# A change to a kernel

A Trainium2 kernel in Tile for eight cores. Each change is traced through the code before it is run; then its result is given, and at the end why.

## The inputs

From the reference program:

~~~python
kernel_name = 'mk_conv_seq_d2_conv_nchw256_12f591'
~~~

The reference program's inputs, by name, type and shape, before any split over the cores:

~~~text
x: bfloat16 [32, 256, 56, 56]
L0_conv_u: bfloat16 [256, 256]
L0_conv_clampVal: bfloat16 [256]
L1_conv_w_conv1: bfloat16 [256, 256]
L1_conv_g1: bfloat16 [256]
L1_conv_b1: bfloat16 [256]
L1_conv_w_dr: bfloat16 [128, 256]
L1_conv_b_dr: bfloat16 [128]
L1_conv_g_dr: bfloat16 [128]
L1_conv_be_dr: bfloat16 [128]
L1_conv_g_row: bfloat16 [128]
L1_conv_be_row: bfloat16 [128]
L1_conv_w_row: bfloat16 [128, 4, 128]
L1_conv_b_row: bfloat16 [512]
L1_conv_w_fc: bfloat16 [256, 512]
L1_conv_b_fc: bfloat16 [256]
~~~

## The kernel

This version passes the check below.

~~~python
from concourse import bass, mybir
from concourse.libnrt import PhysicalAddress, get_dma_mask_from_physical, logical_to_physical_core_id
from concourse.masks import make_identity
AF = mybir.ActivationFunctionType
OP = mybir.AluOpType
AX = mybir.AxisListType
F32 = mybir.dt.float32
BF = mybir.dt.bfloat16
F16 = mybir.dt.float16
NB = 4
HW = 3136
CH = 448
NTOK = 32 * HW
BN = 1.0 / (1.0 + 1e-5) ** 0.5
GROUPS = [(0, 2), (2, 2), (4, 2), (6, 1)]
SEG = HW // 8
TT = 98
STAGES = [(0, s, 2) for s in range(0, 8, 2)] + [(b, s, 4) for b in range(1, NB) for s in (0, 4)]
O1S = 1.0 / 16
DS = 1.0 / 128
SMIN = 2.0 ** -7
ACT_X = [(2, 1)]
DVE_RUNS = [(0, 0, 0), (0, 1, 1), (1, 0, 1), (1, 1, 1), (3, 0, 1)]
P1_ORDER = (
    "R000 R010 M000 R001 R011 M010 E000 M011 E010 R002 R012 M001 E011 M012 E001 D010 M002 E012 M013 E002 "
    "R10- D000 S000 A010 E013 M003 S010 R11- E003 D011 A000 S001 T1010 M100 T2010 D001 A011 M101 E100 "
    "T1000 M110 E101 T1011 M111 A001 D100 R20- E110 M102 T2001 E111 M112 T1001 U0 R21- M103 E102 D110 "
    "S111 E112 S011 M113 E103 U1 S200 A100 E113 U2 R30- M200 D101 A110 T1100 M201 E200 D111 M210 T2100 "
    "A101 E201 M211 T1110 U3 A111 D200 M213 T2110 E210 S110 E211 T1101 M202 E213 T1111 D210 M212 A200 "
    "R31- E202 M203 S101 T1200 E203 U4 M302 E212 D201 T2200 A210 M300 E302 D211 M301 A201 T1210 E300 M310 "
    "U5 T2210 E301 M311 A211 D300 T1201 M303 E310 S201 T2201 E311 S100 T1211 A300 D310 M312 T2211 E303 "
    "M313 E312 T1300 S300 E313 D301 S310 A310 T2300 S301 T1310 D311 A301 S311 Z0 T2310 D312 Z1 A311 T1301 "
    "P A312 T1311 T2311 T1312 T2312 "
)
def input_shard_spec():
    return {"x": (None, None, ("core_a", "core_b", "hbm"), None)}
def kernel(tc, ins, outs):
    nc = tc.nc
    out = outs[0]
    xv = ins["x"].rearrange("(b s) (h p) r c -> b h p s (r c)", s=8, p=128)
    ov = out.rearrange("(b s) (h p) (k r) c -> b k p h s (r c)", s=8, p=128, k=8)
    def col2(v):
        return v.rearrange("(h p) -> p h", p=128)
    with (
        tc.sbuf_pool(name="const", bufs=1) as cp,
        tc.sbuf_pool(name="big", bufs=1) as bp,
        tc.sbuf_pool(name="xp", bufs=4) as xp,
    ):
        mine1 = cp.tile([128, 7], F32, name="mine1")
        ev1 = cp.tile([128, 8, 7], F32, name="ev1")
        mine2 = cp.tile([128, 2], F32, name="mine2")
        ev2 = cp.tile([128, 8, 2], F32, name="ev2")
        p_sb = bp.tile([128, 2, NB, HW], F32, name="p_sb")
        q_sb = bp.tile([128, 2, NB, HW], F16, name="q_sb")
        land = p_sb[:].rearrange("p a b c -> p (a b c)").bitcast(BF).rearrange("p (s h c) -> p s h c", h=2, c=HW)
        qf = q_sb[:].rearrange("p a b c -> p (a b c)").bitcast(F32)
        junk = [qf[:, 0:896], qf[:, 896:1792]]
        yv = q_sb[:].bitcast(BF)
        u_sb = cp.tile([128, 2, 256], BF, name="u_sb")
        nc.scalar.dma_start(out=u_sb[:], in_=ins["L0_conv_u"].rearrange("(t p) o -> p t o", p=128))
        warm = cp.tile([128, 1], F32, name="warm")
        nc.vector.memset(warm[:], 0.0)
        nc.scalar.activation(out=warm[:], in_=warm[:], func=AF.Sigmoid)
        setup = tc.sbuf_pool(name="setup", bufs=1)
        sp = setup.__enter__()
        w1_sb = sp.tile([128, 2, 256], BF, name="w1_sb")
        wdr_sb = sp.tile([128, 256], BF, name="wdr_sb")
        wrow_sb = sp.tile([128, 4, 128], BF, name="wrow_sb")
        wfc_sb = sp.tile([128, 2, 128, 4], BF, name="wfc_sb")
        vecs = sp.tile([128, 16], BF, name="vecs")
        rows = sp.tile([128, 3, 128], BF, name="rows")
        g1b = sp.tile([128, 256], BF, name="g1b")
        idb = cp.tile([128, 128], BF, name="idb")
        idh = cp.tile([128, 128], F16, name="idh")
        make_identity(nc, idb[:])
        nc.gpsimd.tensor_copy(out=idh[:], in_=idb[:])
        idf = sp.tile([128, 128], F32, name="idf")
        def split3(dst, src, tmp):
            nc.vector.tensor_copy(out=dst[:, :, 0], in_=src)
            nc.vector.tensor_tensor(out=tmp, in0=src, in1=dst[:, :, 0], op=OP.subtract)
            nc.vector.tensor_copy(out=dst[:, :, 1], in_=tmp)
            nc.vector.tensor_tensor(out=dst[:, :, 2], in0=tmp, in1=dst[:, :, 1], op=OP.subtract)
        def load_rows(q):
            for i, key in enumerate(("L1_conv_b_dr", "L1_conv_g_dr", "L1_conv_be_dr")):
                q.dma_start(out=rows[:, i, :], in_=ins[key][:].unsqueeze(0).to_broadcast([128, 128]))
            q.dma_start(out=g1b[:], in_=ins["L1_conv_g1"][:].unsqueeze(0).to_broadcast([128, 256]))
        def load_weights(q):
            with nc.allow_non_contiguous_dma("small vectors"):
                for key, c0, n in (("L0_conv_clampVal", 0, 2), ("L1_conv_g1", 2, 2), ("L1_conv_b1", 4, 2),
                                   ("L1_conv_g_dr", 6, 1), ("L1_conv_g_row", 7, 1), ("L1_conv_be_row", 8, 1),
                                   ("L1_conv_b_fc", 9, 2), ("L1_conv_b_row", 11, 4)):
                    v = ins[key]
                    q.dma_start(out=vecs[:, c0:c0 + n], in_=col2(v) if n == 2 else v.rearrange("(p j) -> p j", p=128))
            q.dma_start(out=w1_sb[:], in_=ins["L1_conv_w_conv1"].rearrange("(t p) o -> p t o", p=128))
            q.dma_start(out=wdr_sb[:], in_=ins["L1_conv_w_dr"][:, :])
            q.dma_start(out=wrow_sb[:], in_=ins["L1_conv_w_row"][:, :, :])
            q.dma_start(out=wfc_sb[:], in_=ins["L1_conv_w_fc"].rearrange("(t p) (c j) -> p t c j", p=128, j=4))
        pay = [cp.tile([128, 5, n], F32, name=f"pay{k}") for k, (_, _, n) in enumerate(STAGES)]
        evg = [cp.tile([128, 8, 5, n], F32, name=f"evg{k}") for k, (_, _, n) in enumerate(STAGES)]
        with tc.collective(replica_groups=[list(range(8))], shared_outs=[ev1[:], ev2[:], p_sb[:]] + [e[:] for e in evg],
                           sems=32 + len(STAGES)) as cc:
            s_ag1, s_ag2 = cc.sems[:2]
            s_cr = cc.sems[2:4]
            s_arr = [cc.sems[4 + 7 * i:11 + 7 * i] for i in range(4)]
            s_g = cc.sems[32:]
            in_order = {mybir.EngineType.PE, mybir.EngineType.Activation, mybir.EngineType.DVE, mybir.EngineType.Pool}
            ms = tc.manual_schedule(engines=in_order)
            ms.__enter__()
            ssum = cp.tile([128, 2, 8], F32, name="ssum")
            mx = cp.tile([128, 2, 2, 16], F32, name="mx")
            nc.vector.memset(mx[:], -3.0e38)
            nc.vector.memset(ssum[:], 0.0)
            pone_cm = tc.psum_pool(name="pone", bufs=1)
            pone = pone_cm.__enter__()
            ps1_cm = tc.psum_pool(name="ps1", bufs=3)
            ps1 = ps1_cm.__enter__()
            racc = [pone.tile([128, 512], F32, name=f"qacc{m}") for m in range(2)]
            xt = {}
            XH = [(0, 1176), (1176, 1960), (1960, HW)]
            xq = q_sb[:].rearrange("p a b c -> p (a b c)").bitcast(BF).rearrange("p (s c) -> p s c", c=HW)
            for i, (b, h) in enumerate((b, h) for b in range(NB) for h in range(2)):
                xt[b, h] = xp.tile([128, HW], BF, name="xt")[:] if i < 4 else xq[:, i]
                if i >= 2:
                    nc.sync.dma_start(out=xt[b, h].rearrange("p (s c) -> p s c", c=SEG), in_=xv[b, h])
                if i == 1:
                    for c1, c2 in XH:
                        for k in range(2):
                            nc.sync.dma_start(out=xt[0, k][:, c1:c2].rearrange("p (s c) -> p s c", c=SEG), in_=xv[0, k][:, c1 // SEG:c2 // SEG])
            load_rows(nc.sync)
            load_weights(nc.sync)
            def relu_x(b, h, part):
                c1, c2 = (0, HW) if part is None else XH[part]
                v = xt[b, h][:, c1:c2]
                if (b, h) in ACT_X:
                    i = [t for t in ACT_X if t[1] == h].index((b, h))
                    i = 1 + 3 * i + (part or 0)
                    nc.scalar.activation(out=v, in_=v, func=AF.Relu, accum_out=ssum[:, h, i:i + 1])
                else:
                    nc.vector.tensor_scalar(out=v, in0=v, scalar1=0.0, scalar2=None, op0=OP.max)
            def keep_warm(pool, name, n):
                ps = pool.tile([128, 512], F32, name=name)
                for _ in range(n):
                    nc.tensor.matmul(ps[:], idb[:], u_sb[:].rearrange("p a b -> p (a b)"), start=True, stop=True)
            nd = [0]
            slots = {}
            def slot(kind, m):
                i = slots.get((kind, m), 0)
                slots[(kind, m)] = i + 1
                return mx[:, kind, m, i:i + 1]
            ps_of, d_of = {}, {}
            def mms(b, m, gi):
                c0, n = GROUPS[gi]
                ps = ps_of[b, m, gi] = ps1.tile([128, 2, 512], F32, name="ps")
                for j in range(n):
                    for k in range(2):
                        nc.tensor.matmul(
                            ps[:, j, :CH], u_sb[:, k, m * 128:(m + 1) * 128],
                            xt[b, k][:, (c0 + j) * CH:(c0 + j + 1) * CH],
                            start=(k == 0), stop=(k == 1))
            def evac(b, m, gi):
                c0, n = GROUPS[gi]
                ps = ps_of.pop((b, m, gi))
                dst = p_sb[:, m, b, c0 * CH:(c0 + n) * CH].rearrange("p (j c) -> p j c", c=CH)
                if (b, m, gi // 2) in DVE_RUNS:
                    nc.vector.tensor_scalar(out=dst, in0=ps[:, :n, :CH], scalar1=0.0, scalar2=None, op0=OP.add, op1=OP.max,
                                            accum_out=slot(0, m))
                else:
                    nc.scalar.copy(out=dst, in_=ps[:, :n, :CH])
            def run_of(b, m, ri):
                r0, w = ([(0, 896), (1792, 448), (2688, 224)] if (b, m) == (NB - 1, 1) else [(0, 896), (1792, 672)])[ri]
                return r0, w, p_sb[:, m, b, r0:r0 + w], p_sb[:, m, b, r0 + w:r0 + 2 * w]
            def diff(b, m, ri):
                r0, w, pa, pb_ = run_of(b, m, ri)
                d = d_of[b, m, ri] = qf[:, 896 * (2 + nd[0] % 5):][:, 0:w]
                nd[0] += 1
                nc.gpsimd.tensor_tensor(out=d, in0=pb_, in1=pa, op=OP.subtract)
            def relu_d(b, m, ri):
                d = d_of[b, m, ri]
                nc.scalar.activation(out=d, in_=d, func=AF.Relu)
            def run_min(b, m, ri):
                r0, w, pa, pb_ = run_of(b, m, ri)
                nc.vector.tensor_tensor_reduce(out=junk[0][:, 0:w], in0=d_of[b, m, ri], in1=pb_, scale=1.0, scalar=-3.0e38,
                                               op0=OP.subtract, op1=OP.max, accum_out=slot(1, m))
            def run_max(b, m, ri):
                r0, w, pa, pb_ = run_of(b, m, ri)
                nc.vector.tensor_tensor_reduce(out=junk[1][:, 0:w], in0=pa, in1=d_of[b, m, ri], scale=1.0, scalar=-3.0e38,
                                               op0=OP.add, op1=OP.max, accum_out=slot(0, m))
            pe_x = {h: [(b, h) for b in range(NB) if (b, h) not in ACT_X] for h in range(2)}
            sums = {h: [t for t in P1_ORDER.split() if t[0] == "S" and t[2] == str(h)] for h in range(2)}
            def sum_x(b, h, part):
                tok = f"S{b}{h}{part}"
                js = range(4) if part == 0 else range(4, 7)
                for j in js:
                    nc.tensor.matmul(racc[h][:, :CH], idb[:], xt[b, h][:, j * CH:(j + 1) * CH],
                                     start=(tok == sums[h][0] and j == js[0]), stop=(tok == sums[h][-1] and j == js[-1]))
            srow_ = sp.tile([128, 128], F32, name="srow_")
            s1b = sp.tile([128, 256], F32, name="s1b")
            bd = cp.tile([128, 128], F32, name="bd")
            vf = cp.tile([128, 16], F32, name="vf")
            b1c = vf[:, 4:6]
            berow = vf[:, 8:9]
            brow = vf[:, 11:15]
            cv4 = cp.tile([128, 2, 2], F32, name="cv4")
            ncv4 = cp.tile([128, 2, 2], F32, name="ncv4")
            c1024 = cp.tile([128, 2], F32, name="c1024")
            def small(i):
                if i == 0:
                    nc.gpsimd.tensor_scalar(out=srow_[:], in0=rows[:, 1], scalar1=BN, scalar2=None, op0=OP.mult)
                elif i == 1:
                    nc.gpsimd.tensor_scalar(out=s1b[:], in0=g1b[:], scalar1=BN * O1S, scalar2=None, op0=OP.mult)
                elif i == 2:
                    nc.gpsimd.tensor_tensor(out=bd[:], in0=rows[:, 0], in1=srow_[:], op=OP.mult)
                elif i == 3:
                    nc.gpsimd.tensor_tensor(out=bd[:], in0=bd[:], in1=rows[:, 2], op=OP.add)
                elif i == 4:
                    nc.gpsimd.tensor_scalar(out=bd[:], in0=bd[:], scalar1=-DS, scalar2=None, op0=OP.mult)
                else:
                    nc.gpsimd.tensor_copy(out=vf[:, 0:15], in_=vecs[:, 0:15])
                    for j in range(2):
                        nc.gpsimd.tensor_copy(out=cv4[:, j], in_=vecs[:, 0:2])
                    nc.gpsimd.tensor_scalar(out=ncv4[:], in0=cv4[:], scalar1=-1.0, scalar2=None, op0=OP.mult)
                    nc.gpsimd.memset(c1024[:], 1024.0)
                    nc.gpsimd.tensor_copy(out=idf[:], in_=idb[:])
            qj = cp.tile([128, CH], BF, name="qj")
            def sum_out(h):
                nc.scalar.activation(out=qj[:], in_=racc[h][:, :CH], func=AF.Identity, accum_out=ssum[:, h, 0:1])
            tmp2 = cp.tile([128, 2], F32, name="tmp2")
            mloc = cp.tile([128, 2], F32, name="mloc")
            mp = mine1[:, 4:7].bitcast(BF).rearrange("p (h i) -> p h i", i=3)
            def mean_parts():
                nc.gpsimd.tensor_tensor(out=ssum[:, :, 4:8], in0=ssum[:, :, 4:8], in1=ssum[:, :, 0:4], op=OP.add)
                nc.gpsimd.tensor_tensor(out=ssum[:, :, 6:8], in0=ssum[:, :, 6:8], in1=ssum[:, :, 4:6], op=OP.add)
                nc.gpsimd.tensor_tensor(out=mloc[:], in0=ssum[:, :, 6], in1=ssum[:, :, 7], op=OP.add)
                nc.gpsimd.tensor_scalar(out=mloc[:], in0=mloc[:], scalar1=1.0 / NTOK, scalar2=None, op0=OP.mult)
                nc.gpsimd.tensor_copy(out=mp[:, :, 0], in_=mloc[:])
                nc.gpsimd.tensor_tensor(out=tmp2[:], in0=mloc[:], in1=mp[:, :, 0], op=OP.subtract)
                nc.gpsimd.tensor_copy(out=mp[:, :, 1], in_=tmp2[:])
                nc.gpsimd.tensor_tensor(out=mp[:, :, 2], in0=tmp2[:], in1=mp[:, :, 1], op=OP.subtract)
            wz = p_sb[:, 1, NB - 1, 0:256].bitcast(BF)
            nc.vector.memset(wz, 0.0)
            ps = ps1.tile([128, 2, 512], F32, name="ps")
            for _ in range(7):
                nc.tensor.matmul(ps[:, 0, :], wz[:, 0:128], wz, start=True, stop=True)
            steps = {"R": relu_x, "M": mms, "E": evac, "D": diff, "A": relu_d, "T1": run_min, "T2": run_max, "S": sum_x,
                     "U": small, "Z": sum_out, "P": mean_parts}
            for tok in P1_ORDER.split():
                kind = tok[:2] if tok[0] == "T" else tok[0]
                steps[kind](*[None if c == "-" else int(c) for c in tok[len(kind):]])
            S_row = sp.tile([128, 128], F32, name="S_row")
            S_inv = sp.tile([128, 128], F32, name="S_inv")
            nc.vector.tensor_reduce(out=mine1[:, 0:4], in_=mx[:].rearrange("p a b c -> p (a b) c"), axis=AX.X, op=OP.max)
            inc1 = cc.remote_dma_broadcast_einops(ev1[:], mine1[:], remote_sem=s_ag1, repeat="R p f -> S p R f")
            nc.vector.scalar_tensor_tensor(out=S_row[:], in0=srow_[:], scalar=-1.0, in1=srow_[:], op0=OP.mult, op1=OP.max)
            nc.vector.tensor_scalar(out=S_row[:], in0=S_row[:], scalar1=SMIN, scalar2=None, op0=OP.max)
            nc.vector.reciprocal(out=S_inv[:], in_=S_row[:])
            ps1_cm.__exit__(None, None, None)
            psml_cm = tc.psum_pool(name="psml", bufs=2)
            psml = psml_cm.__enter__()
            pbig_cm = tc.psum_pool(name="pbig", bufs=4)
            pbig = pbig_cm.__enter__()
            uT = sp.tile([128, 2, 256], BF, name="uT")
            for ct in range(2):
                pt = psml.tile([128, 256], BF, name="psm")
                for ot in range(2):
                    nc.tensor.transpose(pt[:, ot * 128:(ot + 1) * 128], u_sb[:, ot, ct * 128:(ct + 1) * 128], idb[:])
                nc.scalar.copy(out=uT[:, ct], in_=pt[:])
            w1T = sp.tile([128, 2, 256], BF, name="w1T")
            for ot in range(2):
                pt = psml.tile([128, 256], BF, name="psm")
                for t in range(2):
                    nc.tensor.transpose(pt[:, t * 128:(t + 1) * 128], w1_sb[:, t, ot * 128:(ot + 1) * 128], idb[:])
                nc.scalar.copy(out=w1T[:, ot], in_=pt[:])
            A0 = sp.tile([128, 2, 256], F32, name="A0")
            for ct in range(2):
                pt = psml.tile([128, 256], F32, name="psm")
                for ot in range(2):
                    nc.tensor.matmul(pt[:], u_sb[:, ot, ct * 128:(ct + 1) * 128], w1T[:, ot], start=(ot == 0), stop=(ot == 1))
                nc.scalar.copy(out=A0[:, ct], in_=pt[:])
            wdT = sp.tile([128, 2, 128], BF, name="wdT")
            pt = psml.tile([128, 256], BF, name="psm")
            for t in range(2):
                nc.tensor.transpose(pt[:, t * 128:(t + 1) * 128], wdr_sb[:, t * 128:(t + 1) * 128], idb[:])
            nc.scalar.copy(out=wdT[:].rearrange("p t j -> p (t j)"), in_=pt[:])
            wfT = cp.tile([128, 4, 256], BF, name="wfT")
            def fc_weights(js):
                for j in js:
                    pt = psml.tile([128, 256], BF, name="psm")
                    for t in range(2):
                        nc.tensor.transpose(pt[:, t * 128:(t + 1) * 128], wfc_sb[:, t, :, j], idb[:])
                    nc.scalar.copy(out=wfT[:, j], in_=pt[:])
            s1c = cp.tile([128, 2], F32, name="s1c")
            nc.gpsimd.tensor_scalar(out=s1c[:], in0=vf[:, 2:4], scalar1=BN * O1S, scalar2=None, op0=OP.mult)
            nc.gpsimd.tensor_scalar(out=b1c, in0=b1c, scalar1=O1S, scalar2=None, op0=OP.mult)
            gm = sp.tile([128, 2], F32, name="gm")
            nc.gpsimd.tensor_scalar(out=gm[:, 0:1], in0=vf[:, 6:7], scalar1=BN, scalar2=None, op0=OP.mult)
            nc.vector.scalar_tensor_tensor(out=gm[:, 0:1], in0=gm[:, 0:1], scalar=-1.0, in1=gm[:, 0:1], op0=OP.mult, op1=OP.max)
            nc.vector.tensor_scalar(out=gm[:, 0:1], in0=gm[:, 0:1], scalar1=SMIN, scalar2=None, op0=OP.max)
            nc.vector.scalar_tensor_tensor(out=gm[:, 1:2], in0=vf[:, 7:8], scalar=BN / (HW * DS * DS), in1=gm[:, 0:1], op0=OP.mult, op1=OP.mult)
            sg = sp.tile([128, 128], F32, name="sg")
            wdrT = cp.tile([128, 2, 128], F16, name="wdrT")
            dTs = [cp.tile([TT, 4, 132], F16, name=f"dT{i}") for i in range(3)]
            wrp = cp.tile([128, 4, 128], F32, name="wrp")
            zb = cp.tile([128, 2], F32, name="zb")
            for dT in dTs:
                nc.gpsimd.memset(dT[:, :, 128:129], 1.0)
            fc_weights(range(4))
            rsum = sp.tile([128, 4], F32, name="rsum")
            for j in range(4):
                nc.scalar.activation(out=qj[:, 0:128], in_=wrow_sb[:, j], func=AF.Identity, accum_out=rsum[:, j:j + 1])
            keep_warm(psml, "psm", 4)
            cc.wait_inc(s_ag1, inc1, acquire=[ev1[:]])
            parts = ev1[:, :, 4:7].bitcast(BF).rearrange("p r (h i) -> p r h i", i=3)
            off = psml.tile([128, 2, 32], F32, name="psm")
            for m in range(2):
                for k in range(2):
                    nc.tensor.matmul(off[:, m, 0:24].rearrange("p (r i) -> p r i", i=3), u_sb[:, k, m * 128:(m + 1) * 128],
                                     parts[:, :, k, :], start=(k == 0), stop=(k == 1))
            keep_warm(psml, "psm", 8)
            gM = cp.tile([128, 4], F32, name="gM")
            nc.vector.tensor_reduce(out=gM[:], in_=ev1[:].rearrange("p r f -> p f r")[:, 0:4], axis=AX.X, op=OP.max)
            offs = cp.tile([128, 2], F32, name="offs")
            nc.vector.tensor_reduce(out=offs[:], in_=off[:, :, 0:24], axis=AX.X, op=OP.add)
            dm = cp.tile([128, 2, 2], F32, name="dm")
            nc.vector.tensor_tensor(out=dm[:, 0], in0=gM[:, 0:2], in1=offs[:], op=OP.subtract)
            nc.vector.tensor_tensor(out=dm[:, 1], in0=gM[:, 2:4], in1=offs[:], op=OP.add)
            nc.vector.tensor_tensor(out=dm[:], in0=dm[:], in1=cv4[:], op=OP.min)
            nc.vector.tensor_tensor(out=dm[:], in0=dm[:], in1=ncv4[:], op=OP.max)
            rng = cp.tile([128, 2], F32, name="rng")
            nc.vector.tensor_tensor(out=rng[:], in0=dm[:, 0], in1=dm[:, 1], op=OP.add)
            nc.vector.scalar_tensor_tensor(out=rng[:], in0=rng[:], scalar=0.0, in1=rng[:], op0=OP.is_equal, op1=OP.add)
            inv = cp.tile([128, 2], F32, name="inv")
            scl = cp.tile([128, 2], F32, name="scl")
            nc.vector.tensor_scalar(out=inv[:], in0=rng[:], scalar1=1.0 / 255.0, scalar2=None, op0=OP.mult)
            nc.vector.reciprocal(out=scl[:], in_=inv[:])
            qb = cp.tile([128, 2], F32, name="qb")
            nc.vector.tensor_tensor(out=qb[:], in0=dm[:, 1], in1=offs[:], op=OP.subtract)
            nc.vector.tensor_tensor(out=qb[:], in0=qb[:], in1=scl[:], op=OP.mult)
            nc.vector.tensor_tensor(out=qb[:], in0=qb[:], in1=c1024[:], op=OP.add)
            rb = sp.tile([128, 4], F32, name="rb")
            rbt = sp.tile([128, 4], F32, name="rbt")
            rbs = sp.tile([128, 4, 3], BF, name="rbs")
            def logit_constants():
                nc.gpsimd.tensor_scalar(out=rb[:], in0=rsum[:], scalar1=berow, scalar2=None, op0=OP.mult)
                nc.gpsimd.tensor_tensor(out=rb[:], in0=rb[:], in1=brow, op=OP.add)
                nc.gpsimd.tensor_copy(out=rbs[:, :, 0], in_=rb[:])
                nc.gpsimd.tensor_tensor(out=rbt[:], in0=rb[:], in1=rbs[:, :, 0], op=OP.subtract)
                nc.gpsimd.tensor_copy(out=rbs[:, :, 1], in_=rbt[:])
                nc.gpsimd.tensor_tensor(out=rbs[:, :, 2], in0=rbt[:], in1=rbs[:, :, 1], op=OP.subtract)
            qacc = [pone.tile([128, 512], F32, name=f"qacc{m}") for m in range(2)]
            mq3 = cp.tile([128, 1], F32, name="mq3")
            qj2 = xp.tile([128, HW], BF, name="xt")[:]
            def clip(v):
                nc.vector.tensor_scalar(out=v, in0=v, scalar1=1024.0, scalar2=1279.0, op0=OP.max, op1=OP.min)
            def clip_sum(b, m):
                dst = q_sb[:, m, b]
                if (b, m) == (0, 0):
                    clip(dst[:, 5 * CH:])
                    clip(dst[:, 0:3 * CH])
                    clip(dst[:, 3 * CH:5 * CH])
                    order = (5, 6, 0, 1, 2, 3, 4)
                else:
                    clip(dst)
                    order = range(7)
                if (b, m) != ACT_Q:
                    for i, j in enumerate(order):
                        nc.tensor.matmul(qacc[m][:, :CH], idh[:], dst[:, j * CH:(j + 1) * CH],
                                         start=(b == 0 and i == 0), stop=(b == NB - 1 and i == 6))
            ACT_Q = (2, 0)
            last = None
            for b in range(NB):
                for m in range(2):
                    s_, b_ = scl[:, m:m + 1], qb[:, m:m + 1]
                    src, dst = p_sb[:, m, b], q_sb[:, m, b]
                    c1, c2 = (3 * CH, 5 * CH) if b == 0 and m == 0 else (1120, 2464)
                    nc.scalar.activation(out=dst[:, 0:c1], in_=src[:, 0:c1], func=AF.Identity, scale=s_, bias=b_)
                    nc.gpsimd.tensor_scalar(out=dst[:, c1:c2], in0=src[:, c1:c2], scalar1=s_, scalar2=b_, op0=OP.mult, op1=OP.add)
                    nc.vector.tensor_scalar(out=dst[:, c2:], in0=src[:, c2:], scalar1=s_, scalar2=b_, op0=OP.mult, op1=OP.add)
                    if last:
                        clip_sum(*last)
                    last = (b, m)
            clip_sum(*last)
            nc.scalar.activation(out=qj2, in_=q_sb[:, ACT_Q[1], ACT_Q[0]], func=AF.Identity, accum_out=mq3[:])
            nc.gpsimd.tensor_tensor(out=bd[:], in0=bd[:], in1=S_inv[:], op=OP.mult)
            nc.gpsimd.tensor_tensor(out=sg[:], in0=srow_[:], in1=S_inv[:], op=OP.mult)
            nc.gpsimd.tensor_scalar(out=sg[:], in0=sg[:], scalar1=DS / O1S, scalar2=None, op0=OP.mult)
            nc.gpsimd.tensor_tensor(out=wdrT[:], in0=wdT[:], in1=sg[:].unsqueeze(1).to_broadcast([128, 2, 128]), op=OP.mult)
            us = cp.tile([128, 2, 256], BF, name="us")
            Af = A0
            Ag = cp.tile([128, 2, 256], F16, name="Ag")
            for ct in range(2):
                nc.vector.scalar_tensor_tensor(out=Af[:, ct], in0=A0[:, ct], scalar=inv[:, ct:ct + 1], in1=s1b[:], op0=OP.mult, op1=OP.mult)
            nc.vector.tensor_copy(out=Ag[:], in_=Af[:])
            for ct in range(2):
                nc.vector.tensor_scalar(out=us[:, ct], in0=uT[:, ct], scalar1=inv[:, ct:ct + 1], scalar2=None, op0=OP.mult)
            mq = cp.tile([128, 2], F32, name="mq")
            nc.scalar.activation(out=qj[:], in_=qacc[0][:, :CH], func=AF.Identity, accum_out=mq[:, 0:1])
            nc.vector.tensor_reduce(out=mq[:, 1:2], in_=qacc[1][:, :CH], axis=AX.X, op=OP.add)
            nc.vector.tensor_tensor(out=mq[:, 0:1], in0=mq[:, 0:1], in1=mq3[:], op=OP.add)
            m2 = mine2[:].bitcast(F16).rearrange("p (h i) -> p h i", i=2)
            nc.vector.tensor_scalar(out=m2[:, :, 0], in0=mq[:], scalar1=1.0 / NTOK, scalar2=None, op0=OP.mult)
            nc.vector.scalar_tensor_tensor(out=m2[:, :, 1], in0=mq[:], scalar=1.0 / NTOK, in1=m2[:, :, 0], op0=OP.mult, op1=OP.subtract)
            inc2 = cc.remote_dma_broadcast_einops(ev2[:], mine2[:], remote_sem=s_ag2, repeat="R p f -> S p R f")
            nc.gpsimd.tensor_scalar(out=wrp[:], in0=wrow_sb[:], scalar1=gm[:, 1:2], scalar2=None, op0=OP.mult)
            nc.gpsimd.tensor_tensor(out=wrp[:], in0=wrp[:], in1=S_row[:].unsqueeze(1).to_broadcast([128, 4, 128]), op=OP.mult)
            logit_constants()
            pw = psml.tile([128, 2, 32], F32, name="psm")
            for t in range(2):
                for k in range(2):
                    nc.tensor.matmul(pw[:, t, 0:24].rearrange("p (r i) -> p r i", i=3), w1T[:, k, t * 128:(t + 1) * 128],
                                     parts[:, :, k, :], start=(k == 0), stop=(k == 1))
            mnv = cp.tile([128, 2], F32, name="mnv")
            nc.vector.tensor_reduce(out=mnv[:], in_=parts.rearrange("p r h i -> p h r i"), axis=AX.XY, op=OP.add)
            ob0 = cp.tile([128, 2], F32, name="ob0")
            nc.vector.tensor_reduce(out=ob0[:], in_=pw[:, :, 0:24], axis=AX.X, op=OP.add)
            nc.vector.tensor_tensor(out=ob0[:], in0=ob0[:], in1=s1c[:], op=OP.mult)
            nc.vector.tensor_tensor(out=ob0[:], in0=ob0[:], in1=b1c, op=OP.add)
            ob = cp.tile([128, 2], F32, name="ob")
            yb = cp.tile([128, 2], F32, name="yb")
            pbs = cp.tile([128, 4], F32, name="pbs")
            def conv1_chunk(b, t, seg):
                ps = pbig.tile([128, 512], F32, name="ps")
                for k in range(2):
                    nc.tensor.matmul(ps[:, :SEG], Ag[:, k, t * 128:(t + 1) * 128], q_sb[:, k, b, seg * SEG:(seg + 1) * SEG],
                                     start=(k == 0), stop=(k == 1))
                return ps
            def y_chunk(b, t, seg):
                ps = pbig.tile([128, 512], F32, name="ps")
                for k in range(2):
                    nc.tensor.matmul(ps[:, :SEG], us[:, k, t * 128:(t + 1) * 128], q_sb[:, k, b, seg * SEG:(seg + 1) * SEG],
                                     start=(k == 0), stop=(k == 1))
                return ps
            early = {(i, t): conv1_chunk(0, t, i) for i in range(2) for t in range(2)}
            keep_warm(psml, "psm", 4)
            cc.wait_inc(s_ag2, inc2, acquire=[ev2[:]])
            parts2 = ev2[:].bitcast(F16).rearrange("p r (h i) -> p r h i", i=2)
            pb = psml.tile([128, 4, 32], F32, name="psm")
            for i, wt in enumerate((Ag, us)):
                for t in range(2):
                    for k in range(2):
                        nc.tensor.matmul(pb[:, 2 * i + t, 0:16].rearrange("p (r i) -> p r i", i=2), wt[:, k, t * 128:(t + 1) * 128],
                                         parts2[:, :, k, :], start=(k == 0), stop=(k == 1))
            nc.vector.tensor_reduce(out=pbs[:], in_=pb[:, :, 0:16], axis=AX.X, op=OP.add)
            nc.vector.tensor_tensor(out=ob[:], in0=ob0[:], in1=pbs[:, 0:2], op=OP.subtract)
            wk_cm = tc.sbuf_pool(name="wk", bufs=2)
            wk = wk_cm.__enter__()
            prod = wfc_sb[:, 0].rearrange("p c j -> p (c j)").rearrange("p (j c) -> p j c", j=4)
            wrT = cp.tile([128, 4, 128], F32, name="wrT")
            o1s, ninc, atts = {}, {}, {}
            nseg = [0]
            def front(k):
                b, s0, n = STAGES[k]
                if b not in o1s:
                    o1s[b] = [xp.tile([128, HW], BF, name="xt")[:].bitcast(F16) for _ in range(2)]
                for seg in range(s0, s0 + n):
                    for t in range(2):
                        ps = early[seg, t] if k == 0 else conv1_chunk(b, t, seg)
                        dst = o1s[b][t][:, seg * SEG:(seg + 1) * SEG]
                        if k > 0 or t == 0:
                            nc.scalar.activation(out=dst, in_=ps[:, :SEG], func=AF.Relu, bias=ob[:, t:t + 1])
                        else:
                            nc.vector.tensor_scalar(out=dst, in0=ps[:, :SEG], scalar1=ob[:, t:t + 1], scalar2=0.0, op0=OP.add, op1=OP.max)
            def cov(k, i, dT):
                G = pone.tile([128, 512], F32, name=f"qacc{nseg[0] % 2}")
                nseg[0] += 1
                for a in range(4):
                    nc.tensor.matmul(G[:, 0:129], dT[:, a, 0:128], dT[:, a, 0:129], start=(a == 0), stop=(a == 3))
                nc.scalar.copy(out=pay[k][:, 4, i:i + 1], in_=G[:, 128:129])
                for j in range(4):
                    nc.vector.tensor_tensor_reduce(out=prod[:, j], in0=wrp[:, j], in1=G[:, 0:128], scale=1.0, scalar=0.0, op0=OP.mult,
                                                   op1=OP.add, accum_out=pay[k][:, j, i:i + 1])
            def mid(k):
                b, s0, n = STAGES[k]
                last = None
                for i, seg in enumerate(range(s0, s0 + n)):
                    pd = psml.tile([TT, 4, 128], F32, name="psm")
                    for a in range(4):
                        t0 = seg * SEG + a * TT
                        for h in range(2):
                            nc.tensor.matmul(pd[:, a], o1s[b][h][:, t0:t0 + TT], wdrT[:, h], start=(h == 0), stop=(h == 1))
                    dT = dTs[(b * 8 + seg) % 3]
                    nc.vector.tensor_tensor(out=dT[:, :, 0:128], in0=pd[:], in1=bd[0:TT].unsqueeze(1).to_broadcast([TT, 4, 128]), op=OP.max)
                    if last:
                        cov(k, *last)
                    last = (i, dT)
                    yield
                cov(k, *last)
                yield
            def exchange(k):
                if k < len(STAGES):
                    ninc[k] = cc.remote_dma_broadcast_einops(evg[k][:], pay[k][:], remote_sem=s_g[k], repeat="R p j s -> S p R j s")
            def logits(k):
                b, s0, n = STAGES[k]
                if k == 0:
                    keep_warm(psml, "psm", 4)
                cc.wait_inc(s_g[k], ninc[k], acquire=[evg[k][:]])
                sums = wk.tile([128, 5, 4], F32, name="sums")[:, :, :n]
                nc.vector.tensor_reduce(out=sums, in_=evg[k][:].rearrange("p r j s -> p j s r"), axis=AX.X, op=OP.add)
                t4 = psml.tile([128, 4, 4], F32, name="psm")[:, :, :n]
                for j in range(4):
                    nc.tensor.matmul(t4[:, j], wrT[:, j], sums[:, 4], start=True, stop=True)
                yield
                r4 = wk.tile([128, 4, 4], F32, name="r4")[:, :, :n]
                nc.vector.tensor_tensor(out=r4, in0=t4, in1=sums[:, 4:5].to_broadcast([128, 4, n]), op=OP.mult)
                nc.vector.tensor_tensor(out=r4, in0=r4, in1=sums[:, 0:4], op=OP.add)
                if k == 0:
                    keep_warm(psml, "psm", 3)
                rr = wk.tile([128, 2, 4, 4], BF, name="rr")[:, :, :, :n]
                nc.vector.tensor_copy(out=rr[:, 0], in_=r4)
                nc.vector.tensor_tensor(out=rr[:, 1], in0=r4, in1=rr[:, 0], op=OP.subtract)
                z = psml.tile([128, 2, 4], F32, name="psm")[:, :, :n]
                att = wk.tile([128, 2, 4], F32, name="att")[:, :, :n]
                attb = wk.tile([128, 2, 4], F32, name="attb")[:, :, :n]
                for t in range(2):
                    for i in range(2):
                        for j in range(4):
                            nc.tensor.matmul(z[:, t], wfT[:, j, t * 128:(t + 1) * 128], rr[:, i, j],
                                             start=(i == 0 and j == 0), stop=(i == 1 and j == 3))
                yield
                for t in range(2):
                    nc.scalar.activation(out=att[:, t], in_=z[:, t], func=AF.Sigmoid, bias=zb[:, t:t + 1])
                nc.vector.tensor_tensor(out=attb, in0=att, in1=yb[:].unsqueeze(2).to_broadcast([128, 2, n]), op=OP.mult)
                atts[k] = att, attb
                yield
            def scaled(k):
                b, s0, n = STAGES[k]
                att, attb = atts[k]
                for i, seg in enumerate(range(s0, s0 + n)):
                    pss = [y_chunk(b, t, seg) for t in range(2)]
                    for t in range(2):
                        dst = yv[:, t, b, seg * SEG:(seg + 1) * SEG]
                        src = pss[t][:, :SEG]
                        if t == 0:
                            nc.scalar.activation(out=dst, in_=src, func=AF.Identity, scale=att[:, t, i:i + 1], bias=attb[:, t, i:i + 1])
                        else:
                            nc.vector.tensor_scalar(out=dst, in0=src, scalar1=yb[:, t:t + 1], scalar2=att[:, t, i:i + 1], op0=OP.add, op1=OP.mult)
            def ship(k):
                b, s0, n = STAGES[k]
                side = s0 // 4
                pieces = [(s0, n, s_arr[side + 2 if n == 2 and s0 % 4 == 0 else side])]
                for arm in tc.SwitchCoreId([mybir.EngineType.Pool, mybir.EngineType.SP], n=256):
                    me = arm.logical % 8
                    base = (arm.logical - me) % 128
                    par = arm.node_id_4 & 1
                    def phys(r):
                        return logical_to_physical_core_id(base + r, par, trn_type="TRN2")
                    def engines(r):
                        return bin(get_dma_mask_from_physical(phys(r), phys(0))).count("1")
                    def store(r, src, p0, np_):
                        for h in range(2):
                            nc.sync.dma_start(out=ov[b, r, :, h, p0:p0 + np_],
                                              in_=src[:, h, p0 * SEG:(p0 + np_) * SEG].rearrange("p (s c) -> p s c", c=SEG))
                    if me == 0:
                        exchange(k + 1)
                        if k == 0:
                            cc.wait_entry_barrier(synchronizes=[ev1[:]])
                            for seg in range(n):
                                store(0, yv[:, :, b], seg, 1)
                        if b > 0:
                            for r in range(1, 8):
                                pa = PhysicalAddress.from_phys(phys(r))
                                mask = get_dma_mask_from_physical(phys(0), phys(r))
                                eng = [e for e in range(16) if mask >> e & 1][r % 8]
                                cc.remote_sem_update(s_cr[side], pid=pa.pnc, routing_id=pa.rid, dma_engine_mask=1 << eng,
                                                     release=[land[:, r - 1, :, side * 4 * SEG:(side + 1) * 4 * SEG]])
                        for p0, np_, sem in pieces:
                            for r in range(1, 8):
                                cc.wait_inc(sem[r - 1], 2 * engines(r), acquire=[land[:, r - 1, :, p0 * SEG:(p0 + np_) * SEG]])
                                store(r, land[:, r - 1], p0, np_)
                            if k > 0:
                                store(0, yv[:, :, b], p0, np_)
                    else:
                        pa = PhysicalAddress.from_phys(phys(0))
                        if b > 0:
                            exchange(k + 1)
                            cc.wait_inc(s_cr[side], 1, block_collective=True)
                        for p0, np_, sem in pieces:
                            c1, c2 = p0 * SEG, (p0 + np_) * SEG
                            for h in range(2):
                                cc.remote_dma(land[:, me - 1, h, c1:c2], yv[:, h, b, c1:c2], remote_sem=sem[me - 1], pid=pa.pnc,
                                              routing_id=pa.rid, dma_engine_mask=get_dma_mask_from_physical(phys(me), phys(0)))
                        if b == 0:
                            exchange(k + 1)
            front(0)
            for _ in mid(0):
                pass
            exchange(0)
            pt = psml.tile([128, 4, 128], F32, name="psm")
            for j in range(4):
                nc.tensor.transpose(pt[:, j], wrp[:, j], idf[:])
            nc.scalar.activation(out=wrT[:], in_=pt[:], func=AF.Copy, scale=-1.0 / HW)
            pz = psml.tile([128, 2, 4], F32, name="psm")
            for t in range(2):
                for j in range(4):
                    nc.tensor.matmul(pz[:, t, 0:3], wfT[:, j, t * 128:(t + 1) * 128], rbs[:, j, :], start=(j == 0), stop=(j == 3))
            nc.vector.tensor_reduce(out=zb[:], in_=pz[:, :, 0:3], axis=AX.X, op=OP.add)
            nc.vector.tensor_tensor(out=zb[:], in0=zb[:], in1=vf[:, 9:11], op=OP.add)
            nc.vector.tensor_tensor(out=yb[:], in0=mnv[:], in1=pbs[:, 2:4], op=OP.subtract)
            for k in range(len(STAGES)):
                ahead = iter(())
                if k + 1 < len(STAGES):
                    front(k + 1)
                    ahead = mid(k + 1)
                if k > 0:
                    next(ahead, None)
                    next(ahead, None)
                for _ in logits(k):
                    if k > 0:
                        next(ahead, None)
                if k > 1:
                    for _ in ahead:
                        pass
                scaled(k)
                for _ in ahead:
                    pass
                ms.__exit__(None, None, None)
                ship(k)
                ms = tc.manual_schedule(engines=in_order)
                ms.__enter__()
            ms.__exit__(None, None, None)
            wk_cm.__exit__(None, None, None)
            setup.__exit__(None, None, None)
            pbig_cm.__exit__(None, None, None)
            psml_cm.__exit__(None, None, None)
            pone_cm.__exit__(None, None, None)
~~~

## The check

Each version is built for the chip and then run in the instruction-level simulator with its race detector on. The run must end, and the outputs must be finite and agree with the reference within bounds. A version can fail by a data race, a semaphore race, a deadlock, NaN or inf, wrong values, a read of memory that it has not written, or a refusal by the build. The simulator fills memory that was never written with NaN and refuses most reads of bytes that still belong to an earlier tile. Tile gives a tile its slot at its first write; tiles of one tag take their slots in the order in which the code first writes them, while other ready work may be reordered; a deadlock over slots is found when the kernel is built.

## Change 1, to the kernel above

~~~diff
--- before.py
+++ after.py
@@ -95,9 +95,13 @@
             q.dma_start(out=wdr_sb[:], in_=ins["L1_conv_w_dr"][:, :])
             q.dma_start(out=wrow_sb[:], in_=ins["L1_conv_w_row"][:, :, :])
             q.dma_start(out=wfc_sb[:], in_=ins["L1_conv_w_fc"].rearrange("(t p) (c j) -> p t c j", p=128, j=4))
-        pay = [cp.tile([128, 5, n], F32, name=f"pay{k}") for k, (_, _, n) in enumerate(STAGES)]
-        evg = [cp.tile([128, 8, 5, n], F32, name=f"evg{k}") for k, (_, _, n) in enumerate(STAGES)]
-        with tc.collective(replica_groups=[list(range(8))], shared_outs=[ev1[:], ev2[:], p_sb[:]] + [e[:] for e in evg],
+        pay = [cp.tile([128, 9, n], F32, name=f"pay{k}") for k, (_, _, n) in enumerate(STAGES)]
+        evg = []
+        e0 = 0
+        for _, _, n in STAGES:
+            evg.append(p_sb[:, 1, NB - 1, e0:e0 + 72 * n].rearrange("p (r j s) -> p r j s", r=8, j=9))
+            e0 += 72 * n
+        with tc.collective(replica_groups=[list(range(8))], shared_outs=[ev1[:], ev2[:], p_sb[:]],
                            sems=32 + len(STAGES)) as cc:
             s_ag1, s_ag2 = cc.sems[:2]
             s_cr = cc.sems[2:4]
@@ -464,7 +468,7 @@
                 nseg[0] += 1
                 for a in range(4):
                     nc.tensor.matmul(G[:, 0:129], dT[:, a, 0:128], dT[:, a, 0:129], start=(a == 0), stop=(a == 3))
-                nc.scalar.copy(out=pay[k][:, 4, i:i + 1], in_=G[:, 128:129])
+                nc.scalar.copy(out=pay[k][:, 8, i:i + 1], in_=G[:, 128:129])
                 for j in range(4):
                     nc.vector.tensor_tensor_reduce(out=prod[:, j], in0=wrp[:, j], in1=G[:, 0:128], scale=1.0, scalar=0.0, op0=OP.mult,
                                                    op1=OP.add, accum_out=pay[k][:, j, i:i + 1])
@@ -484,32 +488,33 @@
                     last = (i, dT)
                     yield
                 cov(k, *last)
+                t4 = psml.tile([128, 4, 4], F32, name="psm")[:, :, :n]
+                for j in range(4):
+                    nc.tensor.matmul(t4[:, j], wrT[:, j], pay[k][:, 8], start=True, stop=True)
+                nc.scalar.copy(out=pay[k][:, 4:8], in_=t4)
                 yield
             def exchange(k):
                 if k < len(STAGES):
-                    ninc[k] = cc.remote_dma_broadcast_einops(evg[k][:], pay[k][:], remote_sem=s_g[k], repeat="R p j s -> S p R j s")
+                    ninc[k] = cc.remote_dma_broadcast_einops(evg[k], pay[k][:], remote_sem=s_g[k], repeat="R p j s -> S p R j s")
             def logits(k):
                 b, s0, n = STAGES[k]
                 if k == 0:
                     keep_warm(psml, "psm", 4)
-                cc.wait_inc(s_g[k], ninc[k], acquire=[evg[k][:]])
-                sums = wk.tile([128, 5, 4], F32, name="sums")[:, :, :n]
-                nc.vector.tensor_reduce(out=sums, in_=evg[k][:].rearrange("p r j s -> p j s r"), axis=AX.X, op=OP.add)
-                t4 = psml.tile([128, 4, 4], F32, name="psm")[:, :, :n]
-                for j in range(4):
-                    nc.tensor.matmul(t4[:, j], wrT[:, j], sums[:, 4], start=True, stop=True)
-                yield
+                cc.wait_inc(s_g[k], ninc[k], acquire=[evg[k]])
+                sums = wk.tile([128, 9, 4], F32, name="sums")[:, :, :n]
+                nc.vector.tensor_reduce(out=sums, in_=evg[k].rearrange("p r j s -> p j s r"), axis=AX.X, op=OP.add)
                 r4 = wk.tile([128, 4, 4], F32, name="r4")[:, :, :n]
-                nc.vector.tensor_tensor(out=r4, in0=t4, in1=sums[:, 4:5].to_broadcast([128, 4, n]), op=OP.mult)
+                nc.vector.tensor_tensor(out=r4, in0=sums[:, 4:8], in1=sums[:, 8:9].to_broadcast([128, 4, n]), op=OP.mult)
                 nc.vector.tensor_tensor(out=r4, in0=r4, in1=sums[:, 0:4], op=OP.add)
-                if k == 0:
-                    keep_warm(psml, "psm", 3)
                 rr = wk.tile([128, 2, 4, 4], BF, name="rr")[:, :, :, :n]
                 nc.vector.tensor_copy(out=rr[:, 0], in_=r4)
                 nc.vector.tensor_tensor(out=rr[:, 1], in0=r4, in1=rr[:, 0], op=OP.subtract)
-                z = psml.tile([128, 2, 4], F32, name="psm")[:, :, :n]
+                zt = psml.tile([128, 512], F32, name="psm")
+                z = zt[:, 0:8].rearrange("p (t s) -> p t s", t=2)[:, :, :n]
                 att = wk.tile([128, 2, 4], F32, name="att")[:, :, :n]
-                attb = wk.tile([128, 2, 4], F32, name="attb")[:, :, :n]
+                attb = wk.tile([128, 4], F32, name="attb")[:, :n]
+                for _ in range(4 if k < 4 else 0):
+                    nc.tensor.matmul(zt[:, 8:512], idb[:], u_sb[:].rearrange("p a b -> p (a b)")[:, 0:504], start=True, stop=True)
                 for t in range(2):
                     for i in range(2):
                         for j in range(4):
@@ -518,7 +523,7 @@
                 yield
                 for t in range(2):
                     nc.scalar.activation(out=att[:, t], in_=z[:, t], func=AF.Sigmoid, bias=zb[:, t:t + 1])
-                nc.vector.tensor_tensor(out=attb, in0=att, in1=yb[:].unsqueeze(2).to_broadcast([128, 2, n]), op=OP.mult)
+                nc.scalar.activation(out=attb, in_=att[:, 0], func=AF.Copy, scale=yb[:, 0:1])
                 atts[k] = att, attb
                 yield
             def scaled(k):
@@ -530,7 +535,7 @@
                         dst = yv[:, t, b, seg * SEG:(seg + 1) * SEG]
                         src = pss[t][:, :SEG]
                         if t == 0:
-                            nc.scalar.activation(out=dst, in_=src, func=AF.Identity, scale=att[:, t, i:i + 1], bias=attb[:, t, i:i + 1])
+                            nc.scalar.activation(out=dst, in_=src, func=AF.Identity, scale=att[:, t, i:i + 1], bias=attb[:, i:i + 1])
                         else:
                             nc.vector.tensor_scalar(out=dst, in0=src, scalar1=yb[:, t:t + 1], scalar2=att[:, t, i:i + 1], op0=OP.add, op1=OP.mult)
             def ship(k):
@@ -581,13 +586,15 @@
                         if b == 0:
                             exchange(k + 1)
             front(0)
-            for _ in mid(0):
-                pass
-            exchange(0)
+            ahead = mid(0)
+            next(ahead)
+            next(ahead)
             pt = psml.tile([128, 4, 128], F32, name="psm")
             for j in range(4):
                 nc.tensor.transpose(pt[:, j], wrp[:, j], idf[:])
             nc.scalar.activation(out=wrT[:], in_=pt[:], func=AF.Copy, scale=-1.0 / HW)
+            next(ahead)
+            exchange(0)
             pz = psml.tile([128, 2, 4], F32, name="psm")
             for t in range(2):
                 for j in range(4):
~~~

### Trace

1. Hunks in order.
 - `pay[k]` grows from 5 to 9 rows. `evg[k]` stops being a tile of its own and becomes a view of `p_sb[:, 1, NB - 1, ...]`, 72n floats per stage. `shared_outs` loses the evg list; the semaphore count is unchanged.
 - `cov`: the mean column moves from row 4 to row 8.
 - `mid`: after its last `cov` it takes a `t4` tile (tag "psm"), runs four matmuls with `wrT`, and ACT copies into `pay[k][:, 4:8]`.
 - `exchange`/`logits`: views without `[:]`; `sums` has 9 rows; `t4`, one `yield` and `keep_warm(..., 3)` go. `z` becomes columns 0:8 of a bank-sized `zt`, with filler matmuls in 8:512 for k < 4.
 - `attb` keeps only t = 0, computed on ACT; `scaled` indexes it without t.
 - Startup: `mid(0)` is stepped by hand around the `wrT` transpose, then `exchange(0)`.

2. Does the evg carve fit? STAGES has four stages of n = 2 and six of n = 4. Offsets are 0, 144, 288, 432, 576, 864, and so on, ending at 72·32 = 2304 floats, below 3136. Each slice has 72n = 8·9·n elements, matching "(r j s)" with r=8, j=9. No two stages share bytes. Closed.

3. Does it collide with `land`? `p_sb` holds 8·3136 floats per partition, which as bf16 is 50176 = 8·6272, so `land` has s = 0..7. `p_sb[:, 1, 3]` starts at float 7·3136 = 21952, bf16 43904 = 7·6272, exactly s = 7. Every use is `land[:, r - 1]` with r = 1..7 or `me - 1` with me = 1..7, that is s = 0..6. The eighth block is never a landing place.

4. Could a peer's broadcast overwrite `p_sb[:, 1, 3]` while this core still reads it? Phase 1 reads (`run_min`, `run_max`, `diff`) precede quantization. Quantization of (3,1) reads it on ACT (0:1120), Pool (1120:2464) and DVE (2464:). All three write `q_sb[:, 1, 3]`; `clip_sum(3,1)` clips the whole row, so it follows all three. The matmuls into `qacc[1]` (ACT_Q is (2,0), so (3,1) goes through PE) follow the clip, and `tensor_reduce(out=mq[:, 1:2], in_=qacc[1]...)` follows those. `mine2` comes from mq, so this core's `inc2` broadcast follows every read.
 On the peer, `cc.wait_inc(s_ag2, inc2, acquire=[ev2[:]])` precedes `pb`, then `pbs`, `ob`, `front(0)`, `mid(0)`, `pay[0]` and `exchange(0)`. Every row of `pay[0]` derives from `o1s`, which is biased by `ob`. The chain is by data at each hop and the wait is for the full count from all cores. Later exchanges come later still. The early `wz` use is earlier on the same chain. Closed by `pbs`.

5. Is the shared declaration enough? `p_sb[:]` remains in `shared_outs`, and `land`, another view of it, is already a remote destination. How the builder checks destinations is not printed; the view lies inside a declared output. `wait_inc(... acquire=[evg[k]])` covers exactly the bytes that the DVE reduce reads.

6. Is every row of `pay` written before `exchange`? Rows 0:4 come from `accum_out=pay[k][:, j, i:i+1]` for i = 0..n-1, row 8 from the ACT copy, rows 4:8 from `nc.scalar.copy(out=pay[k][:, 4:8], in_=t4)`. Shapes: [128,4,n] on both sides. The matmul moving operand `pay[k][:, 8]` is [128,n] fp32, with fp32 `wrT`, as `sums[:, 4]` was. ACT reading PSUM into SBUF is legal.

7. Is `wrT` written before `mid(0)` reads it? `mid(0)`, n = 2: the first `next` makes pd for seg 0; the second makes pd for seg 1 and `cov(0, 0)`; neither touches `wrT`. Then transposes and `nc.scalar.activation(out=wrT...)`. The third `next` runs `cov(0,1)`, t4 and the copy, then yields. `exchange(0)` follows. Closed.

8. Does every later `mid(k+1)` finish before `ship(k)` calls `exchange(k + 1)`? `logits` now yields twice. With n = 4, `mid` yields five times. For k > 1: two steps, two more during logits, the rest drained before `scaled`. For k = 1, stage 2 has n = 2: two steps, third inside logits, the fourth `next(ahead, None)` returns None. For k = 0 the drain follows `scaled`. In all cases `for _ in ahead` completes first.

9. Do the two "psm" slots cycle? Worst trip k = 1: pd0, pd1, then z while pd1 has already been read by its DVE max, then t4 while z awaits its Sigmoid. z and t4 fill two slots. t4's matmuls wait on ACT's row-8 copy, issued before them; ACT then copies t4 and afterwards runs the Sigmoid. ACT never waits on something behind itself. For n = 4: z, pd2, then the Sigmoid, then pd3 takes whichever slot is free, z's or pd2's; cov3 and t4 follow. At startup pd0, pd1, pt, t4, pz each have a reader issued before the tile two later. No cycle.

10. Is the PSUM sharing in `zt` safe? The Trainium skill's PSUM page says that a `start` matmul clears the has_written bits of the whole bank in its quadrants, not the data, so it would break a group still open. The fillers (columns 8:512, N = 504) are issued before z's groups, and PE completes matmuls in order. z's t = 0 group finishes before t = 1's start clears its bits; it needs no further add. The four `t4` groups are single matmuls on disjoint columns. Columns 8:512 are never read. The tile is 2 KiB, one bank. Closed.

11. Is the arithmetic the same? `t4` is linear in the mean column: summing `wrT`-products over eight cores equals the product with the summed column. `r4` then multiplies `sums[:, 4:8]` by `sums[:, 8:9]`, and adds `sums[:, 0:4]`, matching the moved rows. No row-4 use of the old meaning remains.

12. Is the new ACT instruction legal? `nc.scalar.activation(out=attb, in_=att[:, 0], func=AF.Copy, scale=yb[:, 0:1])` has shapes [128,n] and a [128,1] pointer scale, which the Trainium skill's ScalarE page allows for an ACTIVATE; it lists Copy as a function in every set, but notes special operand handling for Copy in the back end. No pointer bias is given. `yb` is written before the loop. It yields att·yb, and `scaled` computes src·att + att·yb for t = 0. For t = 1 DVE uses `yb` directly, so the dropped half was unused.

13. Do the wk tiles live long enough? `att` and `attb` have bufs 2 and are consumed in `scaled(k)` of the same trip. Removing evg tiles frees 5120 bytes per partition against 512 added in `pay` and 128 in `sums`, so space falls.

14. Weighing: no fault was found. The riskiest new access is the remote write into `p_sb[:, 1, 3]`; `cc.wait_inc(s_ag2, inc2, acquire=[ev2[:]])` together with `mq` closes it. The residual doubt is the pointer scale with Copy and the builder's treatment of the carved views. The forecast is that the version passes.

Verdict before the run: it passes the check (chance of passing: 85 in 100).

### Result

The version passed the check.

## Why change 1 passed

A near version was refused by the build:

~~~text
ValueError: Not enough space for pool "setup" with 13.9375 kb per partition, max_allocated=0 in MemoryType.SB. There was 10.15625 kb per partition left
Pool allocated at kernel.py:79
~~~

From that version to this one:

~~~diff
--- before.py
+++ after.py
@@ -97,6 +97,10 @@
             q.dma_start(out=wfc_sb[:], in_=ins["L1_conv_w_fc"].rearrange("(t p) (c j) -> p t c j", p=128, j=4))
         pay = [cp.tile([128, 9, n], F32, name=f"pay{k}") for k, (_, _, n) in enumerate(STAGES)]
-        evg = [cp.tile([128, 8, 9, n], F32, name=f"evg{k}") for k, (_, _, n) in enumerate(STAGES)]
-        with tc.collective(replica_groups=[list(range(8))], shared_outs=[ev1[:], ev2[:], p_sb[:]] + [e[:] for e in evg],
+        evg = []
+        e0 = 0
+        for _, _, n in STAGES:
+            evg.append(p_sb[:, 1, NB - 1, e0:e0 + 72 * n].rearrange("p (r j s) -> p r j s", r=8, j=9))
+            e0 += 72 * n
+        with tc.collective(replica_groups=[list(range(8))], shared_outs=[ev1[:], ev2[:], p_sb[:]],
                            sems=32 + len(STAGES)) as cc:
             s_ag1, s_ag2 = cc.sems[:2]
@@ -492,12 +496,12 @@
             def exchange(k):
                 if k < len(STAGES):
-                    ninc[k] = cc.remote_dma_broadcast_einops(evg[k][:], pay[k][:], remote_sem=s_g[k], repeat="R p j s -> S p R j s")
+                    ninc[k] = cc.remote_dma_broadcast_einops(evg[k], pay[k][:], remote_sem=s_g[k], repeat="R p j s -> S p R j s")
             def logits(k):
                 b, s0, n = STAGES[k]
                 if k == 0:
                     keep_warm(psml, "psm", 4)
-                cc.wait_inc(s_g[k], ninc[k], acquire=[evg[k][:]])
+                cc.wait_inc(s_g[k], ninc[k], acquire=[evg[k]])
                 sums = wk.tile([128, 9, 4], F32, name="sums")[:, :, :n]
-                nc.vector.tensor_reduce(out=sums, in_=evg[k][:].rearrange("p r j s -> p j s r"), axis=AX.X, op=OP.add)
+                nc.vector.tensor_reduce(out=sums, in_=evg[k].rearrange("p r j s -> p j s r"), axis=AX.X, op=OP.add)
                 r4 = wk.tile([128, 4, 4], F32, name="r4")[:, :, :n]
                 nc.vector.tensor_tensor(out=r4, in0=sums[:, 4:8], in1=sums[:, 8:9].to_broadcast([128, 4, n]), op=OP.mult)
~~~

The riskiest step is letting peers write `evg` into `p_sb[:, 1, NB - 1, ...]`, bytes this core reads during quantization. ACT, Pool and DVE read that row into `q_sb[:, 1, 3]`; its matmuls into `qacc[1]` feed `mq`, and `mq` feeds `mine2`. A peer's `pay[0]` needs `ob`, hence `pbs`, hence `ev2`, whose readers wait through `cc.wait_inc(s_ag2, inc2, acquire=[ev2[:]])` for every core's send. The first broadcast therefore follows those reads. Later, `land` uses only blocks 0 to 6 (`r - 1`, `me - 1`), while the row is block 7. The stage views end at float 2304 of 3136.

The near version kept `cp.tile([128, 8, 9, n], ...)`: 288 bytes × 32 = 9216 per partition, against 5120 before. `pay` grew by 512. The message shows pool "setup" needing 14272 bytes with 10400 left, 3872 short; undoing the 4608 bytes of growth leaves 736 spare, so the five-row kernel fitted. The carved views return all 9216: 19616 are left for 14272, and `wk` fits in the remaining 5344. The deciding rule, that a pool must fit in what remains, comes from the message; the ordering comes from the code and the settled meaning of `wait_inc`. A chip was not run.

The trace in hindsight. The forecast was right. Step 4 decided it by following the reads of the row through `mq` and `ev2` to the first exchange; steps 2 and 3 closed the overlap. Step 13's 5120, 512 and 128 recount correctly, though it never saw that nine-row tiles would not have fitted. Step 12 is false in one attribution: "notes special operand handling for Copy" is credited to the ScalarE page, but that note stands on the activation-tables page. Step 5 left the builder's destination check unseen. The result settles, for build and simulator, that the carved views are accepted and that `AF.Copy` with a `[128, 1]` scale is accepted.

To carry over. When a receive buffer moves into a tile that is finished with, trace the last local read through to the peer's first send, and check that no other remote landing uses those bytes. Total the rows added to constant tiles against the space left for the next pool.
